# A change to a kernel

A Trainium2 kernel in raw Bass. Each change is traced through the code before it is run; then its result is given, and at the end why.

## The inputs

From the reference program:

~~~python
kernel_name = 'mk_xattn_ffn_d2_seqx_r8_4cc5ed'
~~~

The reference program's inputs, by name, type and shape:

~~~text
x: float32 [32, 128, 128]
ctx_1024: float32 [32, 128, 128]
mask_BxSxS2_ik1: int32 [32, 128, 128]
L0_xattn_Wq: float32 [128, 128]
L0_xattn_Wk: float32 [128, 128]
L0_xattn_Wv: float32 [128, 128]
L0_xattn_Wo: float32 [128, 128]
L0_ffn_W1: float32 [512, 128]
L0_ffn_b1: float32 [512]
L0_ffn_W2: float32 [128, 512]
L0_ffn_b2: float32 [128]
L1_xattn_Wq: float32 [128, 128]
L1_xattn_bq: float32 [128]
L1_xattn_Wk: float32 [32, 128]
L1_xattn_bk: float32 [32]
L1_xattn_Wv: float32 [32, 128]
L1_xattn_bv: float32 [32]
L1_xattn_Wo: float32 [128, 128]
L1_xattn_bo: float32 [128]
L1_xattn_ln_g: float32 [128]
L1_xattn_ln_b: float32 [128]
L1_ffn_wg_red: float32 [16, 128]
L1_ffn_wg: float32 [8, 16]
L1_ffn_w1: float32 [8, 128, 512]
L1_ffn_b1: float32 [8, 512]
L1_ffn_w2: float32 [8, 512, 128]
L1_ffn_b2: float32 [8, 128]
~~~

## The kernel

This version passes the check below. Parts that the changes do not touch are left out, as marked.

~~~python
from contextlib import ExitStack
import numpy as np
import concourse.bass as bass
from concourse import mybir
ALU = mybir.AluOpType
ACT = mybir.ActivationFunctionType
AX = mybir.AxisListType
F32 = mybir.dt.float32
BF16 = mybir.dt.bfloat16
F16 = mybir.dt.float16
I32 = mybir.dt.int32
B, S, D = 32, 128, 128
# ... lines 13 to 47 left out
def build(nc, a, out):
    ctx = ExitStack()
    with ctx:
# ... lines 51 to 181 left out
        before = sb("before", [128, 128], BF16)
# ... lines 183 to 263 left out
        def _(sp):
# ... lines 265 to 270 left out
            def attention(L):
# ... lines 272 to 287 left out
                def stack_q(k):
                    p, b = pair(k), turn(k)
                    if is_pair(p):
                        read, cut = known(4 * (p + P0 - 2)), known(3 * (p + P0) + 3)
                        sp.wait_ge(sem("scoresT_ready"), count(read))
                        sp.wait_ge(sem("q_pieces"), cut)
# ... lines 294 to 297 left out
                def stack_k(k):
                    p, b = pair(k), turn(k)
                    if is_pair(p):
                        cut = known(3 * (p + P0) + 3)
                        sp.wait_ge(sem("k_pieces"), cut)
# ... lines 303 to 370 left out
        def _(pe):
# ... lines 372 to 377 left out
            def attention(L):
# ... lines 379 to 470 left out
                                                  start=False, stop=True, skip_group_check=True)
                    else:
                        for i in range(HQ):
                            h = half * HQ + i
                            for r in range(2):
                                rows = slice(r * TILE, (r + 1) * TILE)
                                mm = nc.tensor.matmul(SCORET[:, r, i * 128:(i + 1) * 128], Ks[pb][rows, h, tb * S:(tb + 1) * S],
                                                      Qs[pb][rows, h, tb * S:(tb + 1) * S], start=True, stop=True)
                    mm.then_inc(sem("scoresT_ready"), 1)
                def pairs_before(p):
                    return min(p, PAIRS - 1) if isinstance(p, int) else p
                def headed_seen(t):
                    if not isinstance(t, int) or t >= 0:
                        pe.wait_ge(sem(f"out_norm{L}"), NORM * t + 2)
                def pv(t, half, k):
                    if not is_batch(t):
                        return
                    if half == 0:
                        pe.wait_ge(sem("outs_ready"), count(t + T0))
                        pe.wait_ge(sem("v_ready"), (pair(k) + P0) + 1)
                    pe.wait_ge(sem("exp_done"), 2 * (t + T0) + half + 1)
                    for r in range(2):
                        c = half * 2 + r
                        for i in range(HQ):
                            at = (packed_head(c, i) if L == 0 else c) * VCOL - r * HALF
                            mm = nc.tensor.matmul(PVOUT[VCOL * i:VCOL * (i + 1), half * 128:(half + 1) * 128],
                                                  Vc[:, k % BODY, at:at + VCOL], P32[:, c, i * 128:(i + 1) * 128],
                                                  start=(r == 0), stop=(r == 1))
                    mm.then_inc(sem("pv_done"), 1)
                def regroup(t, k):
                    if is_batch(t):
                        pe.wait_ge(sem("outs_ready"), t + T0 + 1)
                        headed_seen(t - 1)
                        if k % 2 == 0:
                            pe.wait_ge(sem("v_ready"), pairs_before(pair(k + 4)) + P0 + 1)
                        else:
                            pe.wait_ge(sem("xnT_ready"), pairs_before(pair(k + 7)) + P0 + 1)
                        for n in range(2):
                            mm = nc.tensor.transpose(HEADED[:, n * 128:(n + 1) * 128], outs[:, n, :], eye[:])
                        mm.then_inc(sem("headed"), 1)
                def max_transpose(t):
                    pe.wait_ge(sem("attn_added"), count((t + T0) - 3))
                    if is_batch(t):
                        pe.wait_ge(sem("negmax_split"), 4 * (t + T0) + 4)
                        pe.wait_ge(sem("negmaxT_ready"), count(t + T0))
                        nc.tensor.transpose(MAXT, negp[:].rearrange("p r d h -> p (r d h)"),
                                            eyeb[:]).then_inc(sem("negmax_transposed"), 1)
                def out_transpose(t):
                    if is_batch(t):
                        pe.wait_ge(sem(f"out_norm{L}"), NORM * t + 2)
                        pe.wait_ge(sem("outT_ready"), count(t + T0))
                        nc.tensor.transpose(OUTT, onorm[:], eye[:]).then_inc(sem("out_transposed"), 1)
                def out_project(t):
                    if is_batch(t):
                        if is_batch(t + 3):
                            pe.wait_ge(sem("negmaxT_ready"), t + T0 + 4)
                        pe.wait_ge(sem("outT_ready"), t + T0 + 1)
                        mm = nc.tensor.matmul(OUTP, oT[:], WO, start=True, stop=True)
                        mm.then_inc(sem("out_projected"), 1)
                def project(j, half):
                    if j % 2 == 0:
                        project_q(j + 6, half)
                    else:
                        project_k(j + 5, half)
                def step(t, j):
                    scores(t + 2, 0, j + 2)
                    pv(t - 1, 1, j - 1)
# ... lines 538 to 545 stand in the diff
                    pv(t, 0, j)
                    out_project(t - 2)
                    if j % 2 == 0:
                        project_v(j + 4, t)
                    else:
                        xn_transposes(j + 7, t)
                return step
            def ffn(early):
                def transposes(p, b):
                    if is_pair(p):
                        pe.wait_ge(sem("f_xn_ready"), 2 * p + 2)
                        pe.wait_ge(sem("f_xnT_ready"), count(p - 1))
                        for h in range(2):
                            mm = nc.tensor.transpose(bank[b][:, h * S:(h + 1) * S], fxn[:, b, h, :], eye[:])
                        mm.then_inc(sem("f_transposed"), 1)
                def up(p, b):
                    if is_pair(p):
                        pe.wait_ge(sem("f_xnT_ready"), p + 1)
                        for c in range(FC):
                            if c % 2 == 0:
                                pe.wait_ge(sem("f_relu"), count(FC * (p - 1) + c + 2))
                            mm = nc.tensor.matmul(bank[2 + c // 2][:, c % 2 * PAIR:(c % 2 + 1) * PAIR], F1[:, c * 128:(c + 1) * 128],
                                                  fxnT[:, b, :], start=True, stop=True)
                            if c % 2 == 1:
                                mm.then_inc(sem("f_up"), 1)
                def down(p, b):
                    pe.wait_ge(sem("f_relu"), FC * (p + 1))
                    for h in range(2):
                        pe.wait_ge(sem("f_added"), count(2 * p + h - 1))
                        for c in range(FC):
                            mm = nc.tensor.matmul(bank[(4, 7)[h]][:, 0:128], hT[:, b, c, h * S:(h + 1) * S], F2[:, c, :],
                                                  start=(c == 0), stop=(c == FC - 1))
                        mm.then_inc(sem("f_down"), 1)
                def step(p, b):
                    transposes(p + 2, b)
                    up(p + 1, 1 - b)
                    down(p, b)
                    run_early(early, p)
                pe.wait_ge(sem("attn_added"), B)
                transposes(0, 0)
                transposes(1, 1)
                pe.wait_ge(sem("quantized"), 2)
                pe.wait_ge(sem("ln_folded"), 2)
                up(0, 0)
                pair_loop(pe, step)
                pe.wait_ge(sem("f_added"), 2 * PAIRS)
            def gate():
                G = B // 4
                def transposes(g):
                    pe.wait_ge(sem("m_xn_dve"), 3 * (g + 1))
                    pe.wait_ge(sem("m_xn_act"), g + 1)
                    pe.wait_ge(sem("m_xT_ready"), count(g - 1))
                    for h in range(4):
                        mm = nc.tensor.transpose(bank[g % 2][:, h * S:(h + 1) * S], XR[:, 4 * g + h, 0:D], eye[:])
                    mm.then_inc(sem("m_transposed"), 1)
                def reduced(g):
                    pe.wait_ge(sem("m_xT_ready"), g + 1)
                    pe.wait_ge(sem("m_reduced_read"), count(g - 1))
                    nc.tensor.matmul(bank[2 + g % 2][0:GATE, :], WG[:], mxT[g % 2], start=True, stop=True
                                     ).then_inc(sem("m_reduced"), 1)
                def logits(g):
                    pe.wait_ge(sem("m_reduced_read"), g + 1)
                    pe.wait_ge(sem("logits_centred"), count(g - 1))
                    for h in range(4):
                        mm = nc.tensor.matmul(bank[4 + g % 2][:, h * EXPERTS:(h + 1) * EXPERTS],
                                              xrT[g % 2][:, h * S:(h + 1) * S], wgT[:], start=True, stop=True)
                    mm.then_inc(sem("m_logits"), 1)
# ... lines 613 to 687 left out
        def _(act):
            act.wait_ge(sem("ones_set"), 1)
            nc.scalar.activation(warm[:], ones[:, 0:1], ACT.Exp).then_inc(sem("warm"), 1)
            def attention(L):
                T0, P0 = L * B, L * PAIRS
                def evac_xnT(k):
                    p = pair(k)
                    if is_pair(p):
                        act.wait_ge(sem("xn_transposed"), p + P0 + 1)
                        act.wait_ge(sem("q_projected"), count(p + P0))
                        nc.scalar.copy(xnT[:], XNT).then_inc(sem("xnT_ready"), 1)
                def whole(k, which):
                    p = pair(k)
                    if is_pair(p):
                        m = (128, KV1 * DK)[which]
                        nm = "qk"[which]
                        act.wait_ge(sem(f"{nm}_projected"), p + P0 + 1)
                        act.wait_ge(sem(f"{nm}_pieces"), count(3 * (p + P0)))
                        nc.scalar.activation(full[which][0:m, :], QK[0:m, 0:PAIR], ACT.Identity, bias=cols[0:m, which:which + 1]
                                             ).then_inc(sem(f"{nm}_full"), 1)
                def high(k, which):
                    p = pair(k)
                    if is_pair(p):
                        m = 128 if L == 0 or which == 0 else KV1 * DK
                        nm = "qk"[which]
                        act.wait_ge(sem(f"{nm}_full"), p + P0 + 1)
                        act.wait_ge(sem(f"{nm}_stacked{L}{turn(k - 2)}"), count(16 * (SLOTS + 1 - which) * turns(k - 2)))
                        nc.scalar.copy(piece[which][0:m, 0, :], full[which][0:m, :]).then_inc(sem(f"{nm}_high"), 1)
                def values(k):
                    p = pair(k)
                    if is_pair(p):
                        n_kv = (HEADS, KV1)[L]
                        src = VAL.rearrange("p (b n) -> p b n", b=2)[:, :, 0:n_kv * DK]
                        j = k % BODY
                        act.wait_ge(sem("v_projected"), p + P0 + 1)
                        act.wait_ge(sem("pv_done"), count(4 * (p + P0) - 8))
                        nc.scalar.copy(Vc[:, j:j + 2, 0:n_kv * VCOL].rearrange("p b (h e) -> p b h e", e=VCOL)[:, :, :, 0:DK],
                                       src.rearrange("p b (h d) -> p b h d", d=DK)).then_inc(sem("v_ready"), 1)
                def exps(t, half):
                    if is_batch(t):
                        act.wait_ge(sem("scoresT_ready"), 2 * (t + T0) + half + 1)
                        act.wait_ge(sem("pv_done"), count(2 * (t + T0) + half - 1))
                        nc.scalar.activation(P32[:, half * 2:half * 2 + 2, :], SCORET[:], ACT.Exp, scale=SCALE).then_inc(sem("exp_done"), 1)
                def evac_outs(t):
                    if is_batch(t):
                        act.wait_ge(sem("pv_done"), 2 * (t + T0) + 2)
                        act.wait_ge(sem("headed"), count(t + T0))
                        nc.scalar.copy(outs[:].rearrange("p c q -> p (c q)"), PVOUT[:, 0:256]).then_inc(sem("outs_ready"), 1)
                def evac_max(t, k):
                    if is_batch(t):
                        act.wait_ge(sem("negmax_transposed"), t + T0 + 1)
                        if is_batch(t - 3):
                            act.wait_ge(sem("out_transposed"), (t + T0) - 2)
                        act.wait_ge(sem(f"max_rows{L}{k % 2}"), count(16 * pair(k)))
                        nc.scalar.copy(negpT[k % 2][:], MAXT).then_inc(sem("negmaxT_ready"), 1)
                def evac_out(t):
                    if is_batch(t):
                        act.wait_ge(sem("out_transposed"), t + T0 + 1)
                        act.wait_ge(sem("out_projected"), count(t + T0))
                        nc.scalar.copy(oT[:], OUTT).then_inc(sem("outT_ready"), 1)
                def normalise(k):
                    p = pair(k)
                    if is_pair(p):
                        if L == 0:
                            group = next(g for g, (_, end) in enumerate(GROUPS) if 2 * p < end) if isinstance(p, int) else len(GROUPS) - 1
                            act.wait_ge(sem("shifted0"), 2 * group + 2)
                        else:
                            act.wait_ge(sem("shifted1"), p + 1)
                        act.wait_ge(sem("xn_transposed"), count(p + P0))
                        for i in range(2):
                            x = X[:, 2 * p + i, :] if isinstance(p, int) else X[:, bass.ds(p * 2 + i, 1), :].rearrange("p o d -> p (o d)")
                            at = slice(2 * p + i, 2 * p + i + 1) if isinstance(p, int) else bass.ds(p * 2 + i, 1)
# ... lines 760 to 773 stand in the diff
                            whole(j + 6, 0)
                        else:
                            whole(j + 5, 1)
                    if L == 0 and j % 2 == 0:
                        values(j + 4)
                    if j % 2 == 0:
                        normalise(j + 8)
                    else:
                        evac_xnT(j + 7)
                return step
            def ffn(early):
                def evac_xnT(p, b):
                    if is_pair(p):
                        act.wait_ge(sem("f_transposed"), p + 1)
                        act.wait_ge(sem("f_up"), count(2 * (p - 1)))
                        nc.scalar.copy(fxnT[:, b, :], bank[b][:, 0:PAIR]).then_inc(sem("f_xnT_ready"), 1)
                def relus(p, b):
                    if is_pair(p):
                        for c in range(FC):
                            act.wait_ge(sem("f_up"), 2 * p + c // 2 + 1)
                            act.wait_ge(sem("f_down"), count(2 * (p - 1)))
                            nc.scalar.activation(hT[:, b, c, :], bank[2 + c // 2][:, c % 2 * PAIR:(c % 2 + 1) * PAIR], ACT.Relu,
                                                 bias=F1b[:, c:c + 1]).then_inc(sem("f_relu"), 1)
                def step(p, b):
                    evac_xnT(p + 2, b)
                    relus(p + 1, 1 - b)
                    run_early(early, p)
                evac_xnT(0, 0)
                evac_xnT(1, 1)
                relus(0, 0)
                pair_loop(act, step)
            def gate():
                G = B // 4
                def normalise(g):
                    t = 4 * g + 3
                    nc.scalar.activation(XR[:, t, 0:D], X[:, t, :], ACT.Identity, bias=mshift[:, t:t + 1], scale=mrstd[:, t:t + 1]
                                         ).then_inc(sem("m_xn_act"), 1)
                act.wait_ge(sem("m_shifted"), 1)
                normalise(0)
                for g in range(G + 4):
                    if g >= 4:
                        k = 4 * (g - 4)
                        act.wait_ge(sem("logits_centred"), g - 3)
                        nc.scalar.activation(ex[:, k:k + 4, :], lg[:, k:k + 4, :], ACT.Exp).then_inc(sem("gate_exp"), 1)
                    if g + 1 < G:
                        normalise(g + 1)
                    if g < G:
                        act.wait_ge(sem("m_transposed"), g + 1)
                        act.wait_ge(sem("m_reduced"), count(g - 1))
                        nc.scalar.copy(mxT[g % 2], bank[g % 2][:]).then_inc(sem("m_xT_ready"), 1)
                    if 1 <= g <= G:
                        act.wait_ge(sem("m_reduced"), g)
                        act.wait_ge(sem("m_logits"), count(g - 2))
                        nc.scalar.copy(xrT[(g - 1) % 2][:], bank[2 + (g - 1) % 2][0:GATE, :]).then_inc(sem("m_reduced_read"), 1)
            def experts():
                def step(j, r, turn):
                    n1, n2 = (r + 1) % TURNS, (r + 2) % TURNS
                    if not isinstance(j, int) or j + 2 < BLOCKS:
                        act.wait_ge(sem("b_transposed"), count(j + 3))
                        nc.scalar.copy(bxT[n2], bank[0][:, 0:128]).then_inc(sem("b_xT_ready"), 1)
                    if not isinstance(j, int) or 0 <= j + 1 < BLOCKS:
                        act.wait_ge(sem("b_up"), count(j + 2))
                        for c in range(FC):
                            ins = nc.scalar.activation(bhT[n1][:, c * 128:(c + 1) * 128], bank[1 + n1][:, c * 128:(c + 1) * 128],
                                                       ACT.Gelu, bias=b1e[n1][:, c:c + 1])
                        ins.then_inc(sem("b_gelu"), 1)
                nc.scalar.activation(warm[:], ones[:, 0:1], ACT.Gelu).then_inc(sem("warm"), 1)
# ... lines 841 to 852 left out
        def _(pool):
# ... lines 854 to 860 left out
            nc.gpsimd.iota(XR[:].bitcast(I32)[:, :, TOKEN_AT:TOKEN_AT + 1].rearrange("p t o -> p (t o)"), pattern=[[S, B]], base=0,
                           channel_multiplier=1).then_inc(sem("tokens_numbered"), 1)
            def rstd_of(name, index, n, mv_, rs_, depth=1):
                pool.wait_ge(sem(name + "_stats"), count(2 * n * (index + 1)))
                pool.wait_ge(sem(name), count(n * (index + 1 - depth)))
                nc.gpsimd.tensor_tensor(rs_, mv_[:, :, 1:2].rearrange("p n o -> p (n o)"), powers[:, 5:5 + n], ALU.add).then_inc(sem(name + "_rstd"), 1)
                pool.wait_ge(sem(name + "_rstd"), 2 * index + 1)
                nc.gpsimd.tensor_tensor(rs_, rs_, powers[:, 0:n], ALU.pow).then_inc(sem(name + "_rstd"), 1)
            def x_shift(name, tiles, n, index):
                nc.gpsimd.tensor_tensor(xrs[:, tiles], xmv[:, tiles, 1], powers[:, 5:6].broadcast_to([128, n]), ALU.add
                                        ).then_inc(sem(name + "_rstd"), 1)
                pool.wait_ge(sem(name + "_rstd"), 3 * index + 1)
                nc.gpsimd.tensor_tensor(xrs[:, tiles], xrs[:, tiles], powers[:, 0:1].broadcast_to([128, n]), ALU.pow
                                        ).then_inc(sem(name + "_rstd"), 1)
                pool.wait_ge(sem(name + "_rstd"), 3 * index + 2)
                nc.gpsimd.tensor_tensor(xsh[:, tiles], xmv[:, tiles, 0], xrs[:, tiles], ALU.mult).then_inc(sem(name + "_rstd"), 1)
                pool.wait_ge(sem(name + "_rstd"), 3 * index + 3)
                nc.gpsimd.tensor_tensor(xsh[:, tiles], zero[:, 0:n], xsh[:, tiles], ALU.subtract).then_inc(sem(name), 2)
            def x_group(g):
                lo, end = GROUPS[g]
                pool.wait_ge(sem("x0_stats"), 2 * end)
                x_shift("shifted0", slice(lo, end), end - lo, g)
            def attention(L):
                T0, P0 = L * B, L * PAIRS
                def whole(k, which):
                    p = pair(k)
                    if is_pair(p):
                        nm = "qk"[which]
                        pool.wait_ge(sem(f"{nm}_rotated"), 2 * p + 2)
                        pool.wait_ge(sem(f"{nm}_pieces"), count(3 * (p + P0)))
                        nc.gpsimd.tensor_tensor(full[which][:], rotA[which][:], rotB[which][:], ALU.add).then_inc(sem(f"{nm}_full"), 1)
                def cut(k, which):
                    p = pair(k)
                    if is_pair(p):
                        nm = "qk"[which]
                        m = 128 if L == 0 or which == 0 else KV1 * DK
                        h, f, r, pc = (piece[which][0:m, 0, :], full[which][0:m, :], rest[which][0:m, :], piece[which])
                        pool.wait_ge(sem(f"{nm}_high"), p + P0 + 1)
                        nc.gpsimd.tensor_tensor(pc[0:m, 1, :], f, h, ALU.subtract).then_inc(sem(f"{nm}_pieces"), 1)
                        nc.gpsimd.tensor_tensor(r, f, h, ALU.subtract).then_inc(sem(f"{nm}_pieces"), 1)
                        pool.wait_ge(sem(f"{nm}_pieces"), 3 * (p + P0) + 2)
                        nc.gpsimd.tensor_tensor(pc[0:m, 2, :], r, pc[0:m, 1, :], ALU.subtract).then_inc(sem(f"{nm}_pieces"), 1)
                def split_max(t, k):
                    if is_batch(t):
                        nm = negmax[:, k % 2]
                        pool.wait_ge(sem("maxima"), 2 * (t + T0) + 2)
                        pool.wait_ge(sem("negmax_transposed"), count(t + T0))
                        nc.gpsimd.tensor_tensor(negp[:, :, 0, :], nm, zero[:, 0:HEADS].rearrange("p (r h) -> p r h", r=2), ALU.add).then_inc(sem("negmax_split"), 1)
                        pool.wait_ge(sem("negmax_split"), 4 * (t + T0) + 1)
                        nc.gpsimd.tensor_tensor(negrest[:], nm, negp[:, :, 0, :], ALU.subtract).then_inc(sem("negmax_split"), 1)
                        nc.gpsimd.tensor_tensor(negp[:, :, 1, :], nm, negp[:, :, 0, :], ALU.subtract).then_inc(sem("negmax_split"), 1)
                        pool.wait_ge(sem("negmax_split"), 4 * (t + T0) + 3)
                        nc.gpsimd.tensor_tensor(negp[:, :, 2, :], negrest[:], negp[:, :, 1, :], ALU.subtract).then_inc(sem("negmax_split"), 1)
                def out_rstd(t, k):
                    if is_batch(t):
                        o = orstd[:, k % BODY:k % BODY + 1]
                        pool.wait_ge(sem("out_norm1"), 4 * t + 4)
                        pool.wait_ge(sem("attn_added"), count(t + B + 1 - BODY))
                        nc.gpsimd.tensor_tensor(o, omv[:, k % BODY, 1:2], powers[:, 5:6], ALU.add).then_inc(sem("out_rstd"), 1)
                        pool.wait_ge(sem("out_rstd"), 2 * t + 1)
                        nc.gpsimd.tensor_tensor(o, o, powers[:, 0:1], ALU.pow).then_inc(sem("out_rstd"), 1)
                def add_bias(k):
                    p = pair(k)
                    if is_pair(p):
                        pool.wait_ge(sem("xn_ready"), 2 * (p + P0) + 2)
                        x = X[:, 2 * p:2 * p + 2, :] if isinstance(p, int) else X[:, bass.ds(p * 2, 2), :]
                        nc.gpsimd.tensor_tensor(x, x, rowsb[:, 1:2, :].broadcast_to([128, 2, 128]), ALU.add).then_inc(sem("x_biased"), 1)
# ... lines 928 to 936 stand in the diff
                        out_rstd(t - 1, j - 1)
                return step
            step = attention(0)
            x_group(0)
            for i in range(3):
                nc.gpsimd.memset(Qs[i][:], 0.0).then_inc(sem("stacks_cleared"), 1)
            for t in range(-AHEAD, START):
                if t > -AHEAD:
                    x_group(t + AHEAD)
                run(step, t)
            for g in range(START + AHEAD, len(GROUPS)):
                x_group(g)
            body_loop(pool, step, START)
            pool.wait_ge(sem("gate_unit"), 2)
            nc.gpsimd.tensor_tensor(wgn[:, 1:2], wgn[:, 0:1], powers[0:EXPERTS, 4:5], ALU.pow).then_inc(sem("gate_norm"), 1)
            early = attention(1)
            def ffn_rstd(p, b):
                if is_pair(p):
                    rstd_of("f_xn_ready", p, 2, fmv[:, b], frstd[:, b], 2)
            def ffn_bias(p):
                if is_pair(p):
                    pool.wait_ge(sem("f_xn_ready"), 2 * p + 2)
                    x = X[:, 2 * p:2 * p + 2, :] if isinstance(p, int) else X[:, bass.ds(p * 2, 2), :]
                    nc.gpsimd.tensor_tensor(x, x, rowsb[:, 2:3, :].broadcast_to([128, 2, 128]), ALU.add).then_inc(sem("f_biased"), 1)
            def ffn_step(p, b):
                ffn_rstd(p + 4, b)
                ffn_bias(p + 2)
                if b == 1:
                    pool.wait_ge(sem("x1_stats"), 4 * p + 4)
                    x_shift("shifted1", slice(2 * p - 2, 2 * p + 2), 4, p // 2)
                run_early(early, p)
            pool.wait_ge(sem("weights_loaded"), LOADED)
            pool.wait_ge(sem("ln_folded"), 2)
            for p in range(4):
                ffn_rstd(p, p % 2)
            ffn_bias(0)
            ffn_bias(1)
            every_pair(ffn_step)
            body_loop(pool, early, EARLY - AHEAD)
            pool.wait_ge(sem("m_stats"), 2 * B)
            nc.gpsimd.tensor_tensor(mrstd[:], mmv[:, :, 1], powers[:, 5:6].broadcast_to([128, B]), ALU.add).then_inc(sem("m_rstd"), 1)
            pool.wait_ge(sem("m_rstd"), 1)
            nc.gpsimd.tensor_tensor(mrstd[:], mrstd[:], powers[:, 0:1].broadcast_to([128, B]), ALU.pow).then_inc(sem("m_rstd"), 1)
            pool.wait_ge(sem("tokens_numbered"), 1)
            for t in range(B):
                if t % 4 == 0:
                    pool.wait_ge(sem("slots_ready"), t // 4 + 1)
                    pool.wait_ge(sem("scored"), t // 4 + 1)
                nc.gpsimd.indirect_dma_start(out=rows_d, out_offset=bass.IndirectOffsetOnAxis(ap=sloti[:, t:t + 1], axis=0),
                                             in_=XR[:, t, :], in_offset=None).then_inc(sem("scattered"), 16)
            def step(j, r, turn):
                pool.wait_ge(sem(f"xb_loaded{r}"), 16 * turn)
                pool.wait_ge(sem(f"gone_out{r}"), count(16 * (turn - 1)))
                pool.sem_inc(sem("numbering"), 1)
                nc.gpsimd.tensor_copy(by[r].bitcast(I32)[:, D:D + 1], XB[r].bitcast(I32)[:, TOKEN_AT - D:TOKEN_AT - D + 1]
                                      ).then_inc(sem("b_numbered"), 1)
                pool.wait_ge(sem("b_numbered"), count(j + 1))
                pool.wait_ge(sem("b_y_ready"), count(j + 1))
                pool.sem_inc(sem("going_out"), 1)
                at_ = by[r].bitcast(I32)[:, D:D + 1]
                nc.gpsimd.indirect_dma_start(out=out, out_offset=bass.IndirectOffsetOnAxis(ap=at_, axis=0),
                                             in_=by[r][:, 0:D], in_offset=None).then_inc(sem(f"gone_out{r}"), 16)
            block_loop(pool, step, 0, BLOCKS)
            for r in range(TURNS):
                pool.wait_ge(sem(f"gone_out{r}"), 16 * (BLOCKS // TURNS))
        @block.vector
        def _(dve):
# ... lines 1004 to 1026 left out
            def attention(L):
# ... lines 1028 to 1034 left out
                def rotate(k, which):
# ... lines 1036 to 1038 left out
                    nm = "qk"[which]
                    dve.wait_ge(sem(f"{nm}_projected"), p + P0 + 1)
                    dve.wait_ge(sem(f"{nm}_full"), count(p + P0))
                    for tab, dst, off in ((cosT, rotA, 0), (sinT, rotB, PAIR)):
                        ins = nc.vector.tensor_tensor(
                            dst[which][:].rearrange("p (b s) -> p b s", b=2),
                            QK[:, off:off + PAIR].rearrange("p (b s) -> p b s", b=2),
                            tab[:].unsqueeze(1).broadcast_to([128, 2, 128]), ALU.mult)
                        ins.then_inc(sem(f"{nm}_rotated"), 1)
                def values(k):
                    p, j = pair(k), k % BODY
                    if is_pair(p):
                        m = n_kv * DK
                        dve.wait_ge(sem("v_projected"), p + P0 + 1)
                        dve.wait_ge(sem("pv_done"), count(4 * (p + P0) - 8))
                        v = Vc[:, j:j + 2, 0:n_kv * VCOL].rearrange("p b (h e) -> p b h e", e=VCOL)[:, :, :, 0:DK]
                        bias = rowsb[:, 0, 0:m].rearrange("p (h d) -> p h d", d=DK).unsqueeze(1).broadcast_to([128, 2, n_kv, DK])
                        src = VAL.rearrange("p (b n) -> p b n", b=2)[:, :, 0:m].rearrange("p b (h d) -> p b h d", d=DK)
                        nc.vector.tensor_tensor(v, src, bias, ALU.add).then_inc(sem("v_ready"), 1)
                def make_mask(k):
                    p = pair(k)
                    if not is_pair(p):
                        return
                    dve.wait_ge(sem(f"adj_loaded{turn(k)}"), 16 * turns(k))
                    dve.wait_ge(sem("scoresT_ready"), count(4 * (p + P0) - 8))
                    for i in range(2):
                        ins = nc.vector.scalar_tensor_tensor(mask[:, (k + i) % BODY, :], adj[turn(k)][:, i, :], 0.0, upper[:],
                                                             ALU.is_equal, ALU.max)
                    ins.then_inc(sem("mask_made"), 1)
                def maxima(t, half, k):
                    if is_batch(t):
                        dve.wait_ge(sem("scores_ready"), 2 * (t + T0) + half + 1)
                        dve.wait_ge(sem("negmax_split"), count(4 * (t + T0) - 4))
                        nc.vector.tensor_reduce(negmax[:, k % 2, :, half * HQ:(half + 1) * HQ],
                                                SCORE[:].rearrange("p r (h k) -> p r h k", h=HQ),
                                                AX.X, ALU.max, negate=True).then_inc(sem("maxima"), 1)
                headed = HEADED.rearrange("p (h e) -> p h e", e=HALF)
                def denominators(t):
                    if is_batch(t):
                        dve.wait_ge(sem("headed"), t + T0 + 1)
                        nc.vector.reciprocal(rden[:], headed[:, :, DK:VW].rearrange("p h o -> p (h o)")).then_inc(sem(f"out_norm{L}"), 1)
                def norm_out(t):
                    if is_batch(t):
                        dve.wait_ge(sem("out_transposed"), count(t + T0))
                        dve.wait_ge(sem(f"out_norm{L}"), NORM * t + 1)
                        nc.vector.tensor_tensor(onorm[:].rearrange("p (h d) -> p h d", d=DK), headed[:, :, 0:DK],
                                                rden[:].unsqueeze(2).broadcast_to([128, HEADS, DK]), ALU.mult).then_inc(sem(f"out_norm{L}"), 1)
                def out_stats(t, k):
                    if is_batch(t):
                        dve.wait_ge(sem(f"out_norm{L}"), NORM * t + 2)
                        dve.wait_ge(sem("out_rstd"), count(2 * t - 2 * BODY + 2))
                        nc.vector.bn_stats(ostat[:], onorm[:]).then_inc(sem(f"out_norm{L}"), 1)
                        dve.wait_ge(sem(f"out_norm{L}"), NORM * t + 3)
                        dve.sem_inc(sem("stats_seen"), 1)
                        nc.vector.bn_aggr(omv[:, k % BODY, :], ostat[:]).then_inc(sem(f"out_norm{L}"), 1)
                def pair_of(t, k):
                    return t // 2 if isinstance(t, int) else pair(k)
                def add_out(t, k):
                    if is_batch(t):
                        dve.wait_ge(sem("out_projected"), t + T0 + 1)
                        if L:
                            dve.wait_ge(sem("x_biased"), pair_of(t, k) + 1)
                        x = X[:, t, :] if isinstance(t, int) else X[:, bass.ds(t, 1), :].rearrange("p o d -> p (o d)")
                        if L == 0:
                            nc.vector.tensor_tensor(x, x, OUTP, ALU.add).then_inc(sem("attn_added"), 1)
                        else:
                            dve.wait_ge(sem("out_rstd"), 2 * t + 2)
                            nc.vector.scalar_tensor_tensor(x, OUTP, orstd[:, k % BODY:k % BODY + 1], x, ALU.mult, ALU.add
                                                           ).then_inc(sem("attn_added"), 1)
                def tile_stats(t):
                    if is_batch(t):
                        dve.wait_ge(sem("attn_added"), t + T0 + 1)
                        x = X[:, t, :] if isinstance(t, int) else X[:, bass.ds(t, 1), :].rearrange("p o d -> p (o d)")
                        st = mstats[:, t, :] if isinstance(t, int) else mstats[:, bass.ds(t, 1), :].rearrange("p o d -> p (o d)")
                        nc.vector.bn_stats(st, x).then_inc(sem("m_stats"), 1)
# ... lines 1114 to 1124 stand in the diff
                        else:
                            rotate(j + 5, 1)
                    else:
                        out_stats(t - 1, j - 1)
                    maxima(t + 2, 1, j + 2)
                    if L:
                        tile_stats(t - 3)
                return step
            def ffn(early):
                def x_of(p):
                    if isinstance(p, int):
                        return lambda i: X[:, 2 * p + i, :]
                    return lambda i: X[:, bass.ds(p * 2 + i, 1), :].rearrange("p o d -> p (o d)")
                def stats_of(p, b):
                    if is_pair(p):
                        norm_stats("f_xn_ready", p, 2, x_of(p), fstats[:, b], fmv[:, b])
                def normalise(p, b):
                    if is_pair(p):
                        dve.wait_ge(sem("f_transposed"), count(p - 1))
                        norm_apply("f_xn_ready", p, 2, x_of(p), fmv[:, b], frstd[:, b], lambda i: fxn[:, b, i, :])
                def add(p):
                    dve.wait_ge(sem("f_biased"), p + 1)
                    for h in range(2):
                        dve.wait_ge(sem("f_down"), 2 * p + h + 1)
                        x = x_of(p)(h)
                        nc.vector.tensor_tensor(x, x, bank[(4, 7)[h]][:, 0:128], ALU.add).then_inc(sem("f_added"), 1)
                def x_stats(p):
                    dve.wait_ge(sem("f_added"), 2 * p + 2)
                    for t in range(2 * p, 2 * p + 2):
                        nc.vector.bn_stats(xst[:, t, :], X[:, t, :]).then_inc(sem("x1_stats"), 1)
                    dve.wait_ge(sem("x1_stats"), 4 * p + 2)
                    for t in range(2 * p, 2 * p + 2):
                        nc.vector.bn_aggr(xmv[:, t, :], xst[:, t, :]).then_inc(sem("x1_stats"), 1)
                def step(p, b):
                    stats_of(p + 4, b)
                    normalise(p + 3, 1 - b)
                    add(p)
                    x_stats(p)
                    run_early(early, p)
                dve.wait_ge(sem("attn_added"), B)
                stats_of(0, 0)
                for p in range(3):
                    stats_of(p + 1, (p + 1) % 2)
                    normalise(p, p % 2)
                every_pair(step)
                dve.wait_ge(sem("f_added"), 2 * PAIRS)
            def gate():
                G = B // 4
                dve.wait_ge(sem("attn_added"), 2 * B)
                dve.wait_ge(sem("m_stats"), B)
                for t in range(B):
                    nc.vector.bn_aggr(mmv[:, t, :], mstats[:, t, :]).then_inc(sem("m_stats"), 1)
                dve.wait_ge(sem("m_stats"), 2 * B)
                dve.wait_ge(sem("m_rstd"), 2)
                nc.vector.scalar_tensor_tensor(mshift[:], mmv[:, :, 0], -1.0, mrstd[:], ALU.mult, ALU.mult).then_inc(sem("m_shifted"), 1)
                per = [128, 4, EXPERTS]
                ranks = rank[:].unsqueeze(1).broadcast_to(per)
                def choose(g):
                    tiles = slice(4 * g, 4 * g + 4)
                    src = bank[4 + g % 2][:, 0:4 * EXPERTS].rearrange("p (h e) -> p h e", h=4)
                    dve.wait_ge(sem("m_logits"), g + 1)
                    nc.vector.tensor_reduce(top[:, 0, tiles], src, AX.X, ALU.max, negate=True).then_inc(sem("topped"), 1)
                    dve.wait_ge(sem("topped"), 3 * g + 1)
                    nc.vector.tensor_tensor(lg[:, tiles, :], src, top[:, 0, tiles].unsqueeze(2).broadcast_to(per), ALU.add
                                            ).then_inc(sem("logits_centred"), 1)
                    dve.wait_ge(sem("logits_centred"), g + 1)
                    nc.vector.scalar_tensor_tensor(cand[:, tiles, :], lg[:, tiles, :], 0.0, ranks, ALU.is_ge, ALU.mult).then_inc(sem("topped"), 1)
# ... lines 1192 to 1416 left out
~~~

## The check

Each version is built for the chip and then run in the instruction-level simulator with its race detector on. The run must end, and the outputs must be finite and agree with the reference within bounds. A version can fail by a data race, a semaphore race, a deadlock, NaN or inf, wrong values, a read of memory that it has not written, or a refusal by the build. The simulator fills memory that was never written with NaN and refuses most reads of bytes that still belong to an earlier tile. The race detector takes semaphore waits and drains, with what follows from them, as order. Queue order serves between TensorE's matmuls and transposes, except in the row-tile case below; on another engine it does not order a compute instruction's write after an earlier compute instruction's read, whatever the distance. It also counts as data races, when nothing orders them, two engines on one PSUM bank and 32-partition quadrant, reads included; two matmuls from different row tiles of one tiling mode into one bank and quadrant; and two Pool instructions in which different Q7 cores both read or both write the same 16 partitions, the cores being counted from each operand's start partition. A wait on an engine's compute instruction covers its earlier compute instructions. Most reads of SBUF or PSUM bytes last written under another tensor's name are refused, padding included.

## Change 1, to the kernel above

~~~diff
--- before.py
+++ after.py
@@ -538,8 +538,8 @@
                     scoresT(t, 0, j)
                     max_transpose(t + 1)
                     out_transpose(t - 2)
+                    regroup(t - 1, j - 1)
                     project(j, 0)
-                    regroup(t - 1, j - 1)
                     project(j, 1)
                     scoresT(t, 1, j)
                     scores(t + 2, 1, j + 2)
@@ -760,14 +760,14 @@
                             nc.scalar.activation(xn[:, i, :], x, ACT.Identity, bias=xsh[:, at], scale=xrs[:, at]
                                                  ).then_inc(sem("xn_ready"), 1)
                 def step(t, j):
+                    if j % 2 == 0:
+                        high(j + 4, 1)
+                    else:
+                        high(j + 5, 0)
                     evac_outs(t - 1)
                     exps(t, 0)
                     evac_max(t + 1, j + 1)
                     evac_out(t - 2)
-                    if j % 2 == 0:
-                        high(j + 4, 1)
-                    else:
-                        high(j + 5, 0)
                     exps(t, 1)
                     if L:
                         if j % 2 == 0:
@@ -928,9 +928,12 @@
                 def step(t, j):
                     split_max(t + 1, j + 1)
                     k, which = (j + 4, 1) if j % 2 == 0 else (j + 5, 0)
+                    cut(k, which)
                     if L == 0:
-                        whole(k, which)
-                    cut(k, which)
+                        if j % 2 == 0:
+                            whole(j + 6, 0)
+                        else:
+                            whole(j + 5, 1)
                     if L and j % 2 == 0:
                         add_bias(j + 6)
                     if L:
@@ -1114,11 +1117,11 @@
                 def step(t, j):
                     add_out(t - 3, j - 3)
                     maxima(t + 2, 0, j + 2)
+                    denominators(t - 1)
+                    norm_out(t - 1)
                     if L and j % 2 == 1:
                         values(j + 3)
                         make_mask(j + 3)
-                    denominators(t - 1)
-                    norm_out(t - 1)
                     if L == 0:
                         if j % 2 == 0:
                             rotate(j + 6, 0)
~~~

### Trace

1. The hunks, in order.
 - PE `step`: `regroup(t - 1, j - 1)` moves ahead of `project(j, 0)` (HEADED, `headed`, `v_ready`, `xnT_ready`).
 - ACT `step`: the `high` pair moves to the front (`piece`, `full`, `{nm}_high`).
 - Pool `step`: `cut` goes before `whole`, and at L=0 `whole` takes `(j+6,0)` on even j and `(j+5,1)` on odd j (`full`, `rotA`, `rotB`).
 - DVE `step`: `denominators(t-1)` and `norm_out(t-1)` move ahead of `values(j+3)` and `make_mask(j+3)` (`headed`, `v_ready`, `out_norm`).

2. PE hunk. `regroup(t-1)` waits `outs_ready` at t+T0, fed by ACT `evac_outs(t-1)`. That waits `pv_done` 2(t-1+T0)+2, raised by `pv(t - 1, 1, j - 1)`, which precedes regroup in the PE step. Its `headed_seen(t-2)` needs `out_norm` from DVE's previous step. Does the parity wait close at L=0? For even j, k=j-1 is odd and it waits `xnT_ready` for pair(j+6). ACT's odd step j-1 runs `evac_xnT(j+7)` there, which is the same pair, one step earlier. For odd j it waits `v_ready` for pair(j+3). ACT's even step j-1 ran `values(j+4)`, the same pair. Both come from the previous step at L=0.

3. ACT hunk. Does `high` at the front block `evac_outs`? At even j, `high(j+4,1)` waits `k_full` p+P0+1. With the new Pool order, the odd step j-1 runs `whole(j+4,1)`. At L=1, ACT itself ran `whole(j+4,1)` at its step j-1. At odd j, `high(j+5,0)` needs `q_full`, raised by `whole(j+5,0)` in the even step before. The other wait is on stacking of the previous pair, whose remaining SP lines are left out. The `full` dependence lies one step back, so it closes.

4. Pool hunk. At even j, `cut(j+4,1)` needs `k_high` from ACT's start of step j, then `whole(j+6,0)` needs `q_rotated` 2p+2. DVE `rotate(j+6,0)` runs in step j for that pair, so the producer matches. Overwriting `full[0]` is guarded by `q_pieces` at 3(p+P0), meaning the preceding pair's three cuts. Overwriting `rotA` is guarded in `rotate` by `q_full` at p+P0. Operands and shapes are unchanged, and no new buffer is written. Every pair still gets one `whole` per operand, keyed like `rotate`.

5. DVE hunk at L=0. The `values` block is under `if L`, so L=0 order is unchanged.

6. DVE hunk at L=1, odd j. `denominators(t-1)` quotes `dve.wait_ge(sem("headed"), t + T0 + 1)`, which with t-1 is `headed` >= t+T0. The increment reaching that is `regroup(t-1)`. What does regroup wait for at odd j? k=j-1 is even, so the line is `pe.wait_ge(sem("v_ready"), pairs_before(pair(k + 4)) + P0 + 1)`, with k+4 = j+3.
 - At L=1, the increment for pair(j+3) is DVE's `values(j + 3)`, because ACT runs values only under `L == 0 and j % 2 == 0`.
 - That call now stands after `denominators(t-1)` and `norm_out(t-1)` on the same engine.

7. Numbers, with t and j read as equal, T0=32, PAIRS=16, P0=16. At t=1: DVE waits `headed` >= 33 for batch 0. PE's regroup(0) waits `v_ready` >= 2+16+1 = 19, for pair(4)=2. L=0 supplied 16, and values for pairs 0 and 1 came in steps t=-3 and t=-1, making 18. The 19th is `values(4)` in this very DVE step, behind the blocked wait. Earlier odd steps pass only because `is_batch(t-1)` is false there.
 - A middle trip, t=9: `headed` 41 needs `v_ready` 23, and pair(12)=6 is supplied only by this step. It would have the same shape.
 - The last trips clamp to PAIRS-1 through `pairs_before`, so they would not stall, but t=1 comes first.

8. Could another instruction break the circle? `v_ready` has no other printed incrementer at L=1, and PE runs its queue in program order through a `wait_ge`. In the old order `values` ran before `denominators`: it waited `v_projected` from PE's previous even step (`project_v(j+4)`) and `pv_done`, so regroup could then proceed. That is the order the hunk removed. The Trainium skill's overview page says engines have their own instruction streams and meet only through semaphores, so nothing else releases either side.

9. Weighing: hunks 1 to 3 close on the printed lines, apart from SP stacking that is not printed. The DVE reorder gives a two-engine cycle: DVE waits `headed` from PE, while PE waits `v_ready` from later DVE code. It holds on every schedule, at the first odd L=1 step with a valid preceding batch. The forecast is that the run stops there without finishing.

Verdict before the run: it deadlocks (chance of passing: 3 in 100).

### Result

The version deadlocked.

~~~text
DeadlockException: Deadlock detected!
simulate(): machine quiescent with 10 timeline(s) still parked — deadlock:
  Core 0: DVE waits for PE, PE waits for DVE.
  The program has branches, so an instruction said to be still to come may never run.
  Core 0: DVE is stuck at I-10606 (Reciprocal, kernel.py:1082): headed (Sem170) is 32 and must be >= 33. PE I-3549 (Matmult, kernel.py:509) would add 1, but comes 1 instruction after I-3548, where PE is stuck; 19 more instructions would add to it.
  Core 0: PE is stuck at I-3548 (Matmult, kernel.py:509): v_ready (Sem156) is 18 and must be >= 19. DVE I-10612 (TensorTensor, kernel.py:1060) would add 1, but comes 4 instructions after I-10606, where DVE is stuck; 7 more instructions would add to it.
  Core 0: PL is stuck at I-8760 (EventSemaphore, just before kernel.py:919): out_norm1 (Sem193) is 0 and must be >= 4. DVE I-10606 (Reciprocal, kernel.py:1082) would add 1, but DVE is stuck at it; 79 more instructions would add to it.
  Core 0: SP is stuck at I-447 (EventSemaphore, just before kernel.py:295): scoresT_ready (Sem111) is 67 and must be >= 68. PE I-3557 (Matmult, kernel.py:468) would add 1, but comes 7 instructions after I-3548, where PE is stuck; 36 more instructions would add to it.
  Core 0: ACT is stuck at I-7176 (EventSemaphore, just before kernel.py:730): scoresT_ready (Sem111) is 67 and m
~~~

## Trying a fix

Steps 6 and 7 found this: DVE at the Reciprocal needs `headed` 33 and has 32, while PE's regroup needs `v_ready` 19 and has 18, due from DVE's own `values`. A repair must put only `values(j + 3)` before `denominators(t - 1)`; `make_mask` can stay behind.

~~~diff
--- before.py
+++ after.py
@@ -1118,8 +1118,9 @@
                     add_out(t - 3, j - 3)
                     maxima(t + 2, 0, j + 2)
+                    if L and j % 2 == 1:
+                        values(j + 3)
                     denominators(t - 1)
                     norm_out(t - 1)
                     if L and j % 2 == 1:
-                        values(j + 3)
                         make_mask(j + 3)
                     if L == 0:
~~~

At t=1, `values` waits only for work of PE's previous step: `project_v` and `pv_done` 64. It then raises `v_ready` to 19, so regroup can raise `headed` to 33. `make_mask` serves scores of a later step, and its `scoresT_ready` bound ends at batch t-2, so its later place should not close a circle. No count changes. The remaining risk is a race in left-out lines that the stop hid, which seems small. Chance of passing: 90 in 100.

The patched version passed the check.

The pass confirms that `values(j + 3)` ahead of `denominators(t - 1)` cures the deadlock; the patched version was not run on a chip. The patch adds no order beyond the kernel before the change. It gives up only the part of the DVE hunk that put `denominators` and `norm_out` before `values`; they still precede `make_mask`. The try placed `pv_done` 64 wrongly: the 32 batches of L=0 supply that count, two each, so at t=1 only `project_v` is work of PE's previous step. Neither wait needs the blocked `regroup`. The PE, ACT and Pool hunks stay, but no run tested any of them alone.

## Why change 1 failed

The rule comes from the code and the message: a wait must not need, directly or through other engines, an increment queued behind that same wait. Before the change, `values` stood ahead of `denominators` in the DVE step and waited only for work that PE could finish without it, so `regroup` could then proceed. The overview skill page gives each engine its own instruction stream, synchronized only by semaphores, so a chip would hang too (not run).

The trace in hindsight. The forecast was right, by the true cause, and steps 6 and 7 decided it. Step 3 rested partly on left-out SP lines for the stacking waits. Step 7 read t and j as equal, a guess about left-out helpers that the reported values bear out for t=1. The patched version keeps the PE, ACT and Pool hunks, so its pass bears out the conclusions of steps 2 to 4 as far as this check goes.

To carry over. When a consumer is moved ahead of a producer on one engine, check whether the increment that the consumer waits for itself depends, through one other engine or several, on that producer's increment.
